# A change to a kernel

A Trainium2 kernel in raw Bass. Each change is traced through the code before it is run; then its result is given, and at the end why.

## The inputs

From the reference program:

~~~python
kernel_name = 'mk_adaln_d1_jaxref_r4_93bb07'
~~~

The reference program's inputs, by name, type and shape:

~~~text
L0_attn_x: float32 [4, 1024, 256]
L0_attn_Wq: float32 [256, 256]
L0_attn_Wk: float32 [256, 256]
L0_attn_Wv: float32 [256, 256]
L0_attn_Wo: float32 [256, 256]
L0_ffn_gate_w: float32 [16, 256]
L0_ffn_w_gate: float32 [16, 256, 128]
L0_ffn_w_up: float32 [16, 256, 128]
L0_ffn_w_down: float32 [16, 128, 256]
L0_ffn_ws_gate: float32 [256, 128]
L0_ffn_ws_up: float32 [256, 128]
L0_ffn_ws_down: float32 [128, 256]
L0_c: float32 [4, 256]
L0_wmod: float32 [256, 1536]
~~~

## The kernel

This version passes the check below. Parts that the changes do not touch are left out, as marked.

~~~python
from contextlib import ExitStack
import concourse.bass as bass
from concourse import mybir
ALU = mybir.AluOpType
ACT = mybir.ActivationFunctionType
AX = mybir.AxisListType
F32 = mybir.dt.float32
BF16 = mybir.dt.bfloat16
I32 = mybir.dt.int32
U32 = mybir.dt.uint32
ds = bass.ds
SP, PE = mybir.EngineType.SP, mybir.EngineType.PE
P = 128
MASKED = -1e30
# ... lines 15 to 21 stand in the diff
    NE, _, M = w_gate.shape
    H, SINKS, WINDOW = 16, 4, 128
    DH = D // H
    SCALE = DH ** -0.5
    TOPK, ROUTE_SCALE = 2, 2.5
    C = D // P
    CH = H // C
    HG = H // 4
    TPB = T // P
    TILES = B * TPB
    GROUP = 4
    GPB = TPB // GROUP
    CAP = B * T // P + 1
# ... lines 35 to 47 stand in the diff
        def sb(name, shape, dt=F32):
            return ctx.enter_context(nc.sbuf_tensor(name, shape, dt))
        def sem(name):
            return ctx.enter_context(nc.semaphore(name))
        slots = nc.dram_tensor("slots", (ROWS, DX), F32, kind="Internal").ap()
        ys = nc.dram_tensor("ys", (TOPK * B * T + NPAD * P, D), F32, kind="Internal").ap()
        mod_rows_out = nc.dram_tensor("mod_rows_out", (B, 4 * D), F32, kind="Internal").ap()
        bank = [ctx.enter_context(nc.psum_tensor(f"bank{i}", [P, 512], F32)) for i in range(8)]
        ident = sb("ident", [P, P])
        ident_b = sb("ident_b", [P, P], BF16)
        before_b = sb("before_b", [P, P], BF16)
        ones_b = sb("ones_b", [P, P], BF16)
# ... lines 60 to 65 left out
        expert_row = sb("expert_row", [P, NE])
# ... lines 67 to 71 left out
        h_flat = h_sb[:].rearrange("p j d -> p (j d)")
# ... lines 73 to 85 left out
        w_gu = sb("w_gu", [P, NE * C * 2 * M])
# ... lines 87 to 92 left out
        wmod_flat = wmod_sb[:].rearrange("p c n -> p (c n)")
        kt_bd = wmod_flat[:, 0:H * P].rearrange("p (c i n) -> p c i n", c=C, i=CH)
        mod_col = sb("mod_col", [P, 2 * C * B])
        GA, SB_, CB, GB = range(4)
# ... lines 97 to 104 left out
        xs = sb("xs", [P, TILES * D])
# ... lines 106 to 146 left out
        sg = sb("sg", [P, UNROLL, M])
        act_sb = sb("act_sb", [P, UNROLL, M])
        act_t = sb("act_t", [P, UNROLL, P])
        logit = sb("logit", [P, TPB, NE])
        top_v = sb("top_v", [P, TPB, 8])
        top_i = sb("top_i", [P, TPB, 8], U32)
        top_if = sb("top_if", [P, GROUP, TOPK])
# ... lines 154 to 160 stand in the diff
        slot_i = sb("slot_i", [P, TOPK, TPB], I32)
        val_all = sb("val_all", [P, TOPK, TILES])
        e_neg = sb("e_neg", [P, TOPK * TILES])
# ... lines 164 to 183 stand in the diff
        xt = p_flat[:, 0:UNROLL * DX].rearrange("p (k d) -> p k d", d=DX)
# ... lines 185 to 194 stand in the diff
        col_ready mod_out mod_in sm_gate_ps sm_gate_sb
        sm_veps sm_rs sm_xnr sm_chain sm_hr sm_proj sm_vps sm_kqr sm_vr sm_log sm_sub sm_exp sm_ptp sm_ptr
        sm_ops sm_or sm_otp sm_otr sm_out sm_done
        at_ch at_xn at_xnt at_h at_q at_k at_v at_qs at_ks at_vs at_log at_sub
        at_exp at_pt at_pts at_o at_on at_ot at_ots at_out at_x
# ... lines 200 to 216 stand in the diff
            return mod_bc[:, ds(b * (4 * D) + kind * D, n * D)]
        class Chain:
            def __init__(self, eng, s, i=0, per=0, at=0):
                self.eng, self.s, self.i, self.per, self.n = eng, s, i, per, at
            def done(self, ins, alone=False):
                ins.then_inc(self.s, 1)
                self.n += 1
                wait = wait_apart if alone else type(self.eng).wait_ge
                wait(self.eng, self.s, self.i * self.per + self.n)
        def wait_apart(eng, s, value):
            eng.wait_ge(s, value)
            if not isinstance(value, int):
                eng.sem_inc(S["waited_apart"], 1)
        def pad_rows(j):
            return pads[:, 2 * j:2 * j + DX]
        def pad_experts(eng, engine, first):
            rows = nc.values_load_multi_w_load_instructions(
                misc[0:1, first:first + NE // 2], (engine,), min_val=0, max_val=ROWS - P,
                skip_runtime_bounds_check_because="a count of at most all tokens, on its expert's first row")[1]
# ... lines 236 to 242 stand in the diff
            return nc.values_load_multi_w_load_instructions(
                tab[0:1, ds(first, n)], (engine,), min_val=0, max_val=top,
                skip_runtime_bounds_check_because="the experts' numbers and tiles are clamped where the table is made")[1]
        block = ctx.enter_context(nc.Block())
        @block.sync
        def _(sp):
# ... lines 249 to 259 left out
            for b in range(B):
                dst = xs[:, b * TPB * D:(b + 1) * TPB * D].rearrange("p (j d) -> p j d", d=D)
                sp.dma_start(dst, x[b].rearrange("(j p) d -> p j d", p=P)).then_inc(ld_x[b], 16)
                if b == 0:
                    sp.dma_start(w_route[:, :, NE:NE + M], chunks(ws_gate)).then_inc(S["ld_ws"], 16)
                    sp.dma_start(w_route[:, :, NE + M:NR], chunks(ws_up)).then_inc(S["ld_ws"], 16)
# ... lines 266 to 269 left out
            for b in range(B):
                sp.dma_start(mod_bc[:, b * 4 * D:(b + 1) * 4 * D],
                             mod_rows_out[b:b + 1, :].to_broadcast([P, 4 * D])).then_inc(S["mod_in"], 16)
            sp.wait_ge(S["sm_done"], 1)
            for b in range(B):
                sp.wait_ge(ld_x[b], 16)
# ... lines 276 to 278 left out
            gu = w_gu[:].rearrange("p (c e m) -> p e c m", c=C, m=2 * M)
            for n, w in enumerate((w_gate, w_up)):
                for c in range(C):
                    sp.dma_start(gu[:, :, c, n * M:(n + 1) * M],
# ... lines 283 to 285 left out
            sp.wait_ge(S["const"], N_CONST)
            for s in range(SPARE):
                r = (NE * CAP + s) * P
                sp.dma_start(slots[r:r + P, :], pad_rows(NE + s)).then_inc(S["pad_dmas"], 16)
            sp.wait_ge(S["tables"], 1)
            pad_experts(sp, SP, 0)
            sp.wait_ge(S["tables"], 2)
            last4, fours = tile_count(sp)
            sp.wait_ge(S["pad_dmas"], 16 * (SPARE + NE))
            for s in scattered:
# ... lines 296 to 301 stand in the diff
                    rows = table(SP, TABLE + t, UNROLL, ROWS - P)
                if n > 0:
# ... lines 304 to 309 stand in the diff
                for k in range(UNROLL):
                    wait_apart(sp, ex_tr_ps[k], n)
                    wait_apart(sp, row_ready[k], n)
                    load(rows[k], k)
# ... lines 314 to 342 stand in the diff
            c.done(pool.memset(ident[:], 0.0))
            c.done(pool.affine_select(out=ident[:], in_=ident[:], pattern=[[-1, P]], compare_op=ALU.not_equal,
                                        fill=1.0, base=0, channel_multiplier=1))
            c.done(pool.memset(minus_half[:], -0.5))
            c.done(pool.memset(head_block[:], 1.0))
            c.done(pool.affine_select(out=head_block[:], in_=head_block[:], pattern=[[-SINKS, H]],
                                      compare_op=ALU.is_ge, fill=0.0, base=0, channel_multiplier=1))
            c.done(pool.affine_select(out=head_block[:], in_=head_block[:], pattern=[[SINKS, H]],
                                      compare_op=ALU.is_ge, fill=0.0, base=SINKS - 1, channel_multiplier=-1))
            c.done(pool.memset(own_rows[:], 1.0))
            c.done(pool.affine_select(out=own_rows[:], in_=own_rows[:], pattern=[[-DH, CH]],
                                      compare_op=ALU.is_ge, fill=0.0, base=0, channel_multiplier=1))
            c.done(pool.affine_select(out=own_rows[:], in_=own_rows[:], pattern=[[DH, CH]],
                                      compare_op=ALU.is_ge, fill=0.0, base=DH - 1, channel_multiplier=-1))
            c.done(pool.tensor_copy(ident_b[:], ident[:]))
            c.done(pool.memset(small_mask_b[:], 0.0))
            c.done(pool.affine_select(out=small_mask_b[:], in_=small_mask_b[:],
                                      pattern=[[-SINKS, B], [0, H], [-1, SINKS]], compare_op=ALU.is_ge,
                                      fill=MASKED, base=0, channel_multiplier=1))
            c.done(pool.affine_select(out=small_mask_b[:], in_=small_mask_b[:],
                                      pattern=[[SINKS, B], [0, H], [0, SINKS]], compare_op=ALU.is_ge,
# ... lines 364 to 368 left out
            c.done(pool.affine_select(out=causal_b[:], in_=causal_b[:], pattern=[[-1, P]], compare_op=ALU.is_ge,
                                      fill=MASKED, base=0, channel_multiplier=1))
            c.done(pool.memset(pick_rows[:], 0.0))
            c.done(pool.affine_select(out=pick_rows[:], in_=pick_rows[:], pattern=[[-1, B], [0, SINKS]],
                                      compare_op=ALU.not_equal, fill=1.0, base=0, channel_multiplier=1))
            c.done(pool.memset(before_b[:], 0.0))
            c.done(pool.affine_select(out=before_b[:], in_=before_b[:], pattern=[[-1, P]], compare_op=ALU.is_ge,
                                      fill=1.0, base=0, channel_multiplier=1))
            c.done(pool.memset(ones_b[:], 1.0))
            c.done(pool.memset(v_aug[:], 1.0))
            c.done(pool.memset(counted_b[:], 0.0))
            c.done(pool.memset(pads[:, 0:D], 0.0))
            c.done(pool.memset(pads[:, D:], -1.0))
            c.done(pool.iota(token2[:], pattern=[[2 * P, TILES]], base=0, channel_multiplier=2,
                             allow_small_or_imprecise_dtypes=True))
            c.done(pool.iota(pads[:, D::2], pattern=[[P, NPAD]], base=TOPK * B * T - 1, channel_multiplier=1,
                             allow_small_or_imprecise_dtypes=True))
            c.done(pool.memset(ones_row[:], 1.0))
            c.done(pool.iota(expert_no[:], pattern=[[1, NE]], base=0, channel_multiplier=0,
# ... lines 388 to 397 stand in the diff
                pool.tensor_tensor(rstd[:, r], veps[:, r], minus_half[:, r], ALU.pow).then_inc(S["ln_rstd"], 1)
            def scatter(j):
                for k in range(TOPK):
# ... lines 401 to 411 left out
            for b in range(B):
                rsqrt(b, 1, NORMED[1])
                if b > 0:
                    pool.wait_ge(S["slots_ready"], b * GPB)
# ... lines 416 to 418 left out
                pool.tensor_tensor(wsd_gated[:], wsd_sb[:], mbc(b, GB), ALU.mult).then_inc(S["wsd_ready"], 1)
                if b > 0:
                    scatter(GROUP + 2)
                    scatter(GROUP + 3)
# ... lines 423 to 425 left out
                pool.wait_ge(S["slots_ready"], b * GPB + 1)
# ... lines 427 to 430 left out
            pool.wait_ge(S["slots_ready"], B * GPB)
            for j in range(GROUP, TPB):
                scatter(j)
            pool.wait_ge(S["tables"], 2)
            last4, fours = tile_count(pool)
# ... lines 436 to 453 stand in the diff
            act.dma_start(wmod_sb[:], w_mod.rearrange("(c p) n -> p c n", p=P)).then_inc(S["ld_wmod"], 16)
            for b in range(B):
# ... lines 456 to 464 left out
            act.activation(sm_p[:], sm_p[:], ACT.Exp, scale=SCALE).then_inc(S["sm_exp"], 1)
# ... lines 466 to 469 left out
            act.wait_ge(S["const"], N_CONST)
# ... lines 471 to 480 left out
            def at_exp(b, g):
                act.wait_ge(S["at_sub"], b * (HG + 1) + g + 1)
                if g == HG:
                    act.activation(p_sink[:], p_sink[:], ACT.Exp, scale=SCALE).then_inc(S["at_exp"], 1)
# ... lines 485 to 497 left out
            def second_keys(b, heads):
                for i in heads:
                    last = act.activation(kt_bd[:, 1, i, :], bank[4][:, 2 * P:3 * P], ACT.Copy,
                                          scale=own_rows[:, i:i + 1])
# ... lines 502 to 553 left out
            act.wait_ge(S["tables"], 1)
            pad_experts(act, mybir.EngineType.Activation, NE // 2)
            act.activation(e_neg[:], val_all[:].rearrange("p k t -> p (k t)"), ACT.Exp, scale=-1.0)\
                .then_inc(S["e_ready"], 1)
            act.activation(silu_first[:], ones_row[0:1, 0:1], ACT.Silu)
            act.wait_ge(S["tables"], 2)
            last4, fours = tile_count(act)
            def ex_h(k, n):
                act.wait_ge(ex_tr_ps[k], n)
                copy(ht[:, k, :, :].rearrange("p c n -> p (c n)"), bank[k % 2][:, 0:D]).then_inc(ex_ht[k], 1)
            def ex_weights(k, e):
                copy(w_now[:, k % 2, :, :], w_gu[:].rearrange("p (c n) -> p c n", c=C)[:, :, ds(e, 2 * M)])\
                    .then_inc(ex_w[k], 1)
# ... lines 567 to 572 stand in the diff
            ex_weights(0, e[0])
            ex_h(0, 1)
            for t in range(SURE):
                k, n = t % UNROLL, t // UNROLL + 1
                if k == UNROLL - 1:
                    e = table(ACTE, t + 1, UNROLL, (NE - 1) * 2 * M)
# ... lines 579 to 584 stand in the diff
                for k in range(UNROLL - 1):
                    ex_weights(k + 1, e[k])
                    ex_h(k + 1, n)
                    ex_s(k, n)
# ... lines 589 to 602 stand in the diff
            def transpose(o, i):
                n = i.shape[0]
                return nc.tensor.transpose(o, i, ident[0:n, 0:n])
# ... lines 606 to 617 left out
            for s in range(2 * C):
                for k in range(C):
                    last = mm(bank[2][:, s * B:(s + 1) * B], wmod_sb[:, k, s * P:(s + 1) * P], cond_t[:, k, :],
# ... lines 621 to 653 left out
            pe.wait_ge(S["const"], N_CONST)
# ... lines 655 to 752 left out
            def gate_up(b, j, first=False):
# ... lines 754 to 757 left out
                for k in range(C):
                    last = mm(bank[1][:, 0:NR], ht[:, (j - 1) % UNROLL, k, :], w_route[:, k, :],
# ... lines 760 to 766 left out
            def down(b, j, first=False):
# ... lines 768 to 770 left out
                if not first or j >= 4:
                    pe.wait_ge(S["y_added"], b * TPB + j - 3)
                if j == 2 or j == GROUP + 2:
                    pe.wait_ge(S["rank_read"], b * GPB + j // GROUP)
                mm(bank[3][:, 0:D], act_t[:, (j - 3) % UNROLL, :], wsd_gated[:], start=True, stop=True)\
# ... lines 776 to 785 stand in the diff
                for i in range(GROUP - 1):
                    last = mm(bank[3][:, D + (i + 1) * NE:D + GROUP * NE], ones_b[:],
                              mask_b[:, i:i + 1, :].to_broadcast([P, GROUP - 1 - i, NE]), start=False,
                              stop=(i == GROUP - 2), skip_group_check=True)
# ... lines 790 to 850 left out
            down(B, 0)
            act_tr(B, 1)
# ... lines 853 to 860 stand in the diff
            def ex_tr(k, n):
                pe.wait_ge(xt_in[k], n * 16)
# ... lines 863 to 865 left out
            def ex_gu(k, n):
                pe.wait_ge(ex_ht[k], n)
                for half in range(2):
                    for c in range(C):
                        last = mm(bank[2 + k % 2][:, half * P:(half + 1) * P],
                                  w_now[:, k % 2, c, half * M:(half + 1) * M],
                                  ht[:, k, c, :], start=(c == 0), stop=(c == C - 1))
                last.then_inc(ex_gu_ps[k], 1)
            def ex_dn(k, e, n):
                pe.wait_ge(ex_act_sb[k], n)
                mm(bank[6 + k % 2][:, 0:D], act_t[:, k, :], w_dn[:, ds(e, D)], start=True, stop=True)\
                    .then_inc(ex_y_ps[k], 1)
            e = table(PE, 0, UNROLL, (NE - 1) * 2 * M)
            ex_tr(0, 1)
            for t in range(SURE):
                k, n = t % UNROLL, t // UNROLL + 1
                ex_tr((k + 1) % UNROLL, n if k < UNROLL - 1 else n + 1)
                ex_gu(k, n)
                if t >= 1:
                    ex_dn((k - 1) % UNROLL, e[(k - 1) % UNROLL], n if k >= 1 else n - 1)
                if k == 0 and t > 0:
                    e = table(PE, t, UNROLL, (NE - 1) * 2 * M)
            with pe.Fori(SURE // UNROLL, fours) as u:
                e = table(PE, u * UNROLL - 1, UNROLL + 1, (NE - 1) * 2 * M)
# ... lines 890 to 894 left out
            e = table(PE, last4 * UNROLL + UNROLL - 1, 1, (NE - 1) * 2 * M)
            ex_dn(UNROLL - 1, e[0], fours)
        @block.vector
        def _(dve):
# ... lines 899 to 901 left out
            def at_norm(b, at):
                at.done(v.bn_stats(at_stats[:], xcols(b * TPB + TPB - 1)), alone=True)
                at.done(v.bn_aggr(at_mv[:], at_stats[:]))
                v.tensor_scalar(at_rs[:, 0:1], at_mv[:, 1:2], EPS, None, ALU.add).then_inc(S["ln_veps"], 1)
            def at_xn(b):
                dve.wait_ge(S["ln_rstd"], norm_no(b, "a"))
                v.tensor_scalar(at_xn_sb[:], xcols(b * TPB + TPB - 1), at_mv[:, 0:1], at_rs[:, 1:2], ALU.subtract,
                                ALU.mult).then_inc(S["at_xn"], 1)
            def at_modulate(b):
                dve.wait_ge(S["at_xnt"], b + 1)
                for k in range(C):
                    v.tensor_scalar(at_ht[:, k, :], bank[7][:, k * P:(k + 1) * P],
                                    mod_col[:, ds(b + (C + k) * B, 1)], mod_col[:, ds(b + k * B, 1)],
                                    ALU.mult, ALU.add).then_inc(S["at_h"], 1)
            def at_keys(b):
                dve.wait_ge(S["at_k"], b + 1)
                v.tensor_tensor(kt_bd[:, 0, :, :], bank[5][:, 0:P].unsqueeze(1).to_broadcast([P, CH, P]),
                                own_rows[:].unsqueeze(2).to_broadcast([P, CH, P]), ALU.mult).then_inc(S["at_ks"], 1)
# ... lines 920 to 922 left out
            def at_less_max(b, g, at):
# ... lines 924 to 927 left out
                v.tensor_scalar(less_max[:, hs], m_all[:, hs], -SCALE, None, ALU.mult).then_inc(S["at_sub"], 1)
# ... lines 929 to 937 left out
            def at_add(b, at):
# ... lines 939 to 941 left out
                v.tensor_tensor(tail, tail, o_g[:], ALU.add).then_inc(S["at_x"], 1)
            def norm_stats(b, n, ln):
                r = range(TPB)[NORMED[n]]
                for j in r:
                    v.bn_stats(st[:, j, :], xcols(b * TPB + j)).then_inc(S["ln_ch"], 1)
# ... lines 947 to 954 left out
            def h_tile(b, j, first):
                dve.wait_ge(S["ln_rstd"], norm_no(b, 0 if j < 2 else 1 if j < TPB - 1 else 2))
                v.scalar_tensor_tensor(centred[:, j % 2, :], xcols(b * TPB + j), mv[:, j, 0:1], mbc(b, CB),
                                       ALU.subtract, ALU.mult).then_inc(S["h_cent"], 1)
                if not first:
                    dve.wait_ge(scattered[j // 2], b * (2 * 16 * TOPK))
                wait_apart(dve, S["h_cent"], b * TPB + j + 1)
                v.scalar_tensor_tensor(h_sb[:, j, 0:D], centred[:, j % 2, :], rstd[:, j:j + 1], mbc(b, SB_),
                                       ALU.mult, ALU.add).then_inc(S["h_ready"], 1)
            def activation(b, j):
                k = (j - 1) % TPB
                dve.wait_ge(S["tanh_ready"], b * TPB + j)
                v.scalar_tensor_tensor(act_sb[:, k % UNROLL, :], sg[:, k % UNROLL, :], 1.0, bank[1][:, NE + M:NR],
                                       ALU.add, ALU.mult).then_inc(S["act_ch"], 1)
                v.tensor_scalar(logit[:, k, :], bank[1][:, 0:NE], SATURATED, None, ALU.min)\
                    .then_inc(S["lg_ready"], 1)
                wait_apart(dve, S["act_ch"], b * TPB + j)
                v.scalar_tensor_tensor(act_sb[:, k % UNROLL, :], bank[1][:, NE:NE + M], 0.5,
                                       act_sb[:, k % UNROLL, :], ALU.mult, ALU.mult).then_inc(S["act_ready"], 1)
                wait_apart(dve, S["lg_ready"], b * TPB + j)
                v.max(top_v[:, k, :], logit[:, k, :]).then_inc(S["top_ch"], 1)
                wait_apart(dve, S["top_ch"], b * (2 * TPB) + 2 * j - 1)
                v.max_index(top_i[:, k, :], top_v[:, k, :], logit[:, k, :]).then_inc(S["top_ch"], 1)
            def add_y(b, j):
                dve.wait_ge(S["y_ps"], b * TPB + j - 2)
                x = xcols(b * TPB + j - 3)
                v.tensor_tensor(x, x, bank[3][:, 0:D], ALU.add).then_inc(S["y_added"], 1)
            def chosen(b, j):
                first = b * TPB + j - GROUP
                g = 1 if j == 0 else 0
                r = slice(g * GROUP, (g + 1) * GROUP)
                rt = Chain(dve, S["rt_ch"], b, GPB * RT_CH, -g * RT_CH)
                dve.wait_ge(S["top_ch"], b * (2 * TPB) + 2 * j)
                v.tensor_copy(val_all[:, :, ds(first, GROUP)], top_v[:, r, 0:TOPK].rearrange("p t k -> p k t"))\
                    .then_inc(S["rt_ch"], 1)
                rt.n += 1
                rt.done(v.tensor_copy(top_if[:], top_i[:, r, 0:TOPK]))
                for n in range(TOPK):
                    rt.done(v.tensor_tensor(hot[:, n, :, :], expert_no[:].unsqueeze(1).to_broadcast([P, GROUP, NE]),
                                            top_if[:, :, n:n + 1].to_broadcast([P, GROUP, NE]), ALU.is_equal))
                for col, src in ((D, token2[:, ds(first, GROUP)]), (D + 1, top_if[:, :, 0])):
                    v.tensor_copy(h_sb[:, r, col], src).then_inc(S["rt_ch"], 1)
                    rt.n += 1
                v.tensor_tensor(mask_b[:], hot[:, 0, :, :], hot[:, 1, :, :], ALU.add).then_inc(S["masks"], 1)
                dve.wait_ge(S["masks"], b * GPB + 1 - g)
                rt.done(v.tensor_reduce(mask_sum[:], mask_b[:].rearrange("p t e -> p e t"), AX.X, ALU.add))
# ... lines 1001 to 1008 stand in the diff
                wait_apart(dve, S["y_ps"], b * TPB + j - 2)
                v.tensor_tensor(place[:], bank[3][:, D:D + GROUP * NE].rearrange("p (t e) -> p t e", e=NE),
                                expert_row[:].unsqueeze(1).to_broadcast([P, GROUP, NE]), ALU.add)\
# ... lines 1012 to 1014 left out
            def placed(b, j, rt):
                g = 1 if j == 1 else 0
                dve.wait_ge(S["rank_read"], b * GPB + 1 - g)
                for n in range(TOPK):
                    rt.done(v.tensor_tensor(at_place[:, n, :, :], place[:], hot[:, n, :, :], ALU.mult))
                rt.done(v.tensor_reduce(slot_f[:], at_place[:], AX.X, ALU.add))
                r = slice(g * GROUP, (g + 1) * GROUP)
# ... lines 1022 to 1026 left out
            v.tensor_scalar(sm_rstd[:, 0:1], sm_mv[:, 1:2], EPS, None, ALU.add).then_inc(S["sm_veps"], 1)
# ... lines 1028 to 1036 left out
            for k in range(C):
                view = bank[0][:, k * 2 * NB:(k + 1) * 2 * NB].rearrange("p (n b i) -> p n b i", n=2, b=B)
                for b in range(B):
                    v.tensor_scalar(sm_h[:, k, :, b, :], view[:, :, b, :],
                                    mod_col[:, (C + k) * B + b:(C + k) * B + b + 1],
                                    mod_col[:, k * B + b:k * B + b + 1], ALU.mult, ALU.add).then_inc(S["sm_hr"], 1)
# ... lines 1043 to 1064 left out
            dve.wait_ge(S["const"], N_CONST)
# ... lines 1066 to 1073 left out
            dve.wait_ge(S["const"], N_CONST)
# ... lines 1075 to 1091 left out
            dve.wait_ge(ld_x[0], 16)
            at, ln = Chain(dve, S["at_ch"]), Chain(dve, S["ln_ch"])
# ... lines 1094 to 1105 left out
            v.tensor_tensor(sm_x1, sm_x1, sm_q, ALU.add).then_inc(S["sm_done"], 1)
            dve.wait_ge(S["mod_in"], 16 * B)
            dve.wait_ge(S["ld_ws"], 48)
            for b in range(B):
# ... lines 1110 to 1115 left out
                if not first:
                    rt = chosen(b, 0)
# ... lines 1118 to 1144 left out
                if b + 1 < B:
                    dve.wait_ge(ld_x[b + 1], 16)
                    at_norm(b + 1, at)
                    norm_stats(b + 1, 0, ln)
                rt = chosen(b, 4)
# ... lines 1150 to 1160 left out
                placed(b, 5, rt)
# ... lines 1162 to 1173 left out
            rt = chosen(B, 0)
            ranked(B, 1, rt)
            placed(B, 1, rt)
# ... lines 1177 to 1215 stand in the diff
                dve.wait_ge(ex_silu[k], n)
                v.tensor_tensor(act_t[:, k, :], bank[2 + k % 2][:, P:2 * P], sg[:, k, :], ALU.mult)\
                    .then_inc(ex_act_sb[k], 1)
            def ex_y(k, n, stored):
                dve.wait_ge(ex_y_ps[k], n)
                if stored is not None:
                    dve.wait_ge(y_out[k], stored * 16)
                v.tensor_copy(y_sb[:, k, :], bank[6 + k % 2][:, 0:D]).then_inc(ex_y_sb[k], 1)
            def rows(t, col, k, n):
# ... lines 1225 to 1236 stand in the diff
                    wait_apart(dve, y_out[k], u * 16)
                    rows(u * UNROLL + k, SURE + k, k, n)
                    ex_y((k - 2) % UNROLL, n if k >= 2 else u, u if k >= 2 else u - 1)
# ... lines 1240 to 1254 stand in the diff
        "L0_ffn_w_up", "L0_ffn_w_down", "L0_ffn_ws_gate", "L0_ffn_ws_up", "L0_ffn_ws_down", "L0_c", "L0_wmod"]
_OUTS = [((4, 1024, 256), "float32")]
def kernel(**inputs):
# ... lines 1258 to 1272 left out
    got = tuple(r.results[0][f"out_{i}_dram"] for i in range(len(_OUTS)))
    return got[0]
~~~

## The check

Each version is built for the chip and then run in the instruction-level simulator with its race detector on. The run must end, and the outputs must be finite and agree with the reference within bounds. A version can fail by a data race, a semaphore race, a deadlock, NaN or inf, wrong values, a read of memory that it has not written, or a refusal by the build. The simulator fills memory that was never written with NaN and refuses most reads of bytes that still belong to an earlier tile.

## Change 1, to the kernel above

~~~diff
--- before.py
+++ after.py
@@ -15,7 +15,6 @@
 EPS = 1e-5
 SATURATED = 16.6355
 UNROLL = 4
-SPARE = 2 * UNROLL
 def bass_adaln_attention_moe(nc, x, wq, wk, wv, wo, gate_w, w_gate, w_up, w_down, ws_gate, ws_up,
                              ws_down, cond, w_mod, out):
     B, T, D = x.shape
@@ -35,13 +34,18 @@
     MAX_TILES = (B * T * TOPK - NE) // P + NE
     MAX_TILES += -MAX_TILES % UNROLL
     MIN_TILES = B * T * TOPK // P
+    SURE = MIN_TILES + UNROLL
+    SPARE = SURE + 2 * UNROLL - MIN_TILES
     TABLE = MAX_TILES + UNROLL
     ROWS = (NE * CAP + SPARE) * P
     NB = B * SINKS
     DA = DH + 1
     DX = D + 2
     NPAD = NE + SPARE
-    SURE = MIN_TILES - UNROLL
+    HALVES = B * GPB
+    SEG = HALVES * NE
+    PER_HALF = GROUP * P * TOPK // P
+    ROUND = 2.0 ** 23
     NR = NE + 2 * M
     assert WINDOW == P and D == 2 * P and M == P and H * SINKS == 64
     with ExitStack() as ctx:
@@ -154,7 +158,7 @@
         hot = sb("hot", [P, TOPK, GROUP, NE])
         mask_b = sb("mask_b", [P, GROUP, NE], BF16)
         mask_sum = sb("mask_sum", [P, NE])
-        counted_b = sb("counted_b", [P, 2, NE], BF16)
+        counted_b = sb("counted_b", [P, HALVES + 1, NE], BF16)
         place = sb("place", [P, GROUP, NE])
         at_place = sb("at_place", [P, TOPK, GROUP, NE])
         slot_f = sb("slot_f", [P, TOPK, GROUP])
@@ -164,20 +168,22 @@
         score = sb("score", [P, TOPK, TILES])
         total = sb("total", [P, TILES])
         w_tok = sb("w_tok", [P, TOPK * TILES])
-        steps_no = sb("steps_no", [P, TABLE])
-        row_no = sb("row_no", [P, CAP - 1])
-        n_e = sb("n_e", [P, NE])
-        over = sb("over", [P, NE, CAP - 1])
-        nt_e = sb("nt_e", [P, NE])
-        ones_row = sb("ones_row", [P, NE])
-        end_e = sb("end_e", [P, NE])
+        tile_no = sb("tile_no", [P, 1])
+        ones_row = sb("ones_row", [P, SEG])
+        seg_step = sb("seg_step", [P, SEG])
         tile_e = sb("tile_e", [P, TABLE])
-        jump = sb("jump", [1, NE])
-        past = wmod_flat[:, 0:TABLE * NE].rearrange("p (t e) -> p t e", e=NE)
-        past_jump = wmod_flat[0:1, TABLE * NE:2 * TABLE * NE].rearrange("p (t e) -> p t e", e=NE)
-        past_rows = sb("past_rows", [1, TABLE])
-        n_over = sb("n_over", [1, MAX_TILES // UNROLL])
-        n_fours = sb("n_fours", [1, 1])
+        table_mem = [wmod_flat[:, n * 2 * P:n * 2 * P + 2 * P] for n in range(6)]
+        seg_c = table_mem[0][:, 0:SEG]
+        seg_k = table_mem[1][:, 0:NE + SEG]
+        seg_n = table_mem[2][:, 0:SEG]
+        seg_end = table_mem[3][:, 0:SEG]
+        seg_at = table_mem[4][:, 0:SEG + 1]
+        seg_sel = table_mem[5].rearrange("p (n s) -> p n s", n=2)
+        seg_jump = table_mem[0][:, SEG:2 * SEG]
+        seg_sum = sb("seg_sum", [P, 2])
+        seg_val = sb("seg_val", [P, 2])
+        seg_diag = sb("seg_diag", [P, 2, P], BF16)
+        n_fours = sb("n_fours", [1, 2])
         silu_first = sb("silu_first", [1, 1])
         tab = sb("tab", [1, 2 * TABLE], I32)
         misc = sb("misc", [1, NE + 1], I32)
@@ -185,10 +191,21 @@
         pt_flat = pt_win[:].rearrange("p h n -> p (h n)")
         y_sb = pt_flat[:, 0:UNROLL * D].rearrange("p (k d) -> p k d", d=D)
         row_i = sb("row_i", [P, SURE + UNROLL], I32)
-        QUAD = 4
-        RING = NE * C * 2 * M // (QUAD * TOPK * D)
-        LAST_QUAD = TILES - QUAD
-        got = w_gu[:].rearrange("p (t n d) -> p t n d", n=TOPK, d=D)
+        PAIR = 2
+        PAIRS = TILES // PAIR
+        AHEAD = 2 * (HALVES - 2)
+        got_mem = [h_flat[:, n * 1024:(n + 1) * 1024] for n in range(2)]
+        got_mem += [wmod_flat[:, n * 1024:(n + 1) * 1024] for n in range(3)] + [pt_flat[:, 1024:2048]]
+        RING = len(got_mem)
+        got_mem = [got_mem[p % RING] for p in range(AHEAD)]
+        got_mem += [w_gu[:, n * 1024:(n + 1) * 1024] for n in range(PAIRS - AHEAD)]
+        got_pair = [m.rearrange("p (t n d) -> p t n d", t=PAIR, n=TOPK) for m in got_mem]
+        def half_loaded(h):
+            return (h + 1) * PER_HALF + NE
+        def weigh_at(t):
+            d, odd = divmod(t - half_loaded(0) - 2 * PAIR, 2)
+            return d if d >= 0 and not odd and d < TILES else None
+        HEAD = sum(weigh_at(t) is not None for t in range(SURE))
         names = """
         ld_cond ld_wmod ld_small ld_wqk ld_wv ld_ws ld_exp x_small pad_dmas
         const setup_t cond_ready mod_ps mod_rows mod_ready col_ps
@@ -200,17 +217,20 @@
         ln_ch ln_veps ln_rstd h_cent h_ready wsd_ready
         tr_ps tr_sb gu_ps tanh_ready act_ch act_ready aps_ready act_t_sb y_ps y_added lg_ready top_ch rt_ch masks rank_ps
         rank_read slots_ready
-        cnt_ps tb tables waited_apart e_ready part_ready both_ready gated_ready out_ready saved
+        cnt_ps seg_ready seg_ps tb tables waited_apart e_ready part_ready both_ready gated_ready out_ready saved
         """.split()
         S = {n: sem(n) for n in names}
         ld_x = [sem(f"ld_x{b}") for b in range(B)]
         (xt_in, ex_tr_ps, ex_ht, ex_gu_ps, ex_silu, ex_act_sb, ex_w, ex_y_ps, ex_y_sb, row_ready,
-         y_out, got_in) = [
+         y_out) = [
             [sem(f"{n}{k}") for k in range(UNROLL)] for n in """
             xt_in ex_tr_ps ex_ht ex_gu_ps ex_silu ex_act_sb ex_w ex_y_ps ex_y_sb row_ready
-            y_out got_in""".split()]
+            y_out""".split()]
         scattered = [sem(f"scattered{j}") for j in range(0, TPB, 2)]
-        got_last = ld_x
+        got_in = [sem(f"got_in{r}") for r in range(RING)]
+        got_last = ld_x[0:PAIR]
+        def got(d, n):
+            return got_pair[d // PAIR][:, d % PAIR, n, :]
         def xcols(t):
             return xs[:, ds(t * D, D)]
         def mbc(b, kind, n=1):
@@ -236,7 +256,7 @@
             for j, row in enumerate(rows):
                 eng.dma_start(slots[ds(row, P), :], pad_rows(first + j)).then_inc(S["pad_dmas"], 16)
         def tile_count(eng):
-            last4 = eng.value_load(misc[0:1, NE:NE + 1], min_val=MIN_TILES // UNROLL - 1,
+            last4 = eng.value_load(misc[0:1, NE:NE + 1], min_val=SURE // UNROLL,
                                    max_val=MAX_TILES // UNROLL - 1)
             return last4, eng.snap(last4 + 1)
         def table(engine, first, n, top):
@@ -296,6 +316,18 @@
                 sp.wait_ge(s, 2 * 16 * TOPK * B)
             def load(row, k):
                 sp.dma_start(xt[:, k, :], slots[ds(row, P), :]).then_inc(xt_in[k], 16)
+            def load_rows(p):
+                t = p * PAIR
+                sp.dma_start(got_pair[p], ys[t * TOPK * P:(t + PAIR) * TOPK * P, :]
+                             .rearrange("(t p n) d -> p t n d", t=PAIR, n=TOPK)).then_inc(got_in[p % RING], 16)
+            def save(t, n):
+                sp.wait_ge(S["out_ready"], t + n)
+                b, j = divmod(t, TPB)
+                sp.dma_start(out[b, j * P:(j + n) * P, :].rearrange("(t p) d -> p t d", p=P),
+                             xs[:, t * D:(t + n) * D].rearrange("p (t d) -> p t d", d=D)).then_inc(S["saved"], 16)
+            def half_done(h):
+                for k in range(UNROLL):
+                    sp.wait_ge(y_out[k], half_loaded(h) // UNROLL * 16)
             for t in range(SURE + UNROLL):
                 k, n = t % UNROLL, t // UNROLL
                 if k == 0:
@@ -304,6 +336,18 @@
                     sp.wait_ge(ex_tr_ps[k], n)
                     sp.wait_ge(row_ready[k], n)
                 load(rows[k], k)
+                h, at = divmod(t - half_loaded(0), PER_HALF)
+                if 0 <= h < HALVES - 3 and at < 2:
+                    if at == 0:
+                        half_done(h)
+                    load_rows(2 * h + at)
+                h = h - 2
+                if h >= 0 and at == 0:
+                    save(h * GROUP, GROUP)
+            h = HALVES - 3
+            half_done(h)
+            load_rows(2 * h)
+            load_rows(2 * h + 1)
             with sp.Fori(SURE // UNROLL, fours) as u:
                 rows = table(SP, u * UNROLL + TABLE + UNROLL, UNROLL, ROWS - P)
                 n = sp.snap(u + 1)
@@ -314,29 +358,18 @@
             for k in range(UNROLL):
                 wait_apart(sp, y_out[k], fours * 16)
                 wait_apart(sp, xt_in[k], fours * 16 + 16)
-            def load_rows(t, n):
-                at = t % (RING * QUAD)
-                sp.dma_start(got[:, at:at + n, :, :],
-                             ys[t * TOPK * P:(t + n) * TOPK * P, :].rearrange("(t p n) d -> p t n d", t=n, n=TOPK))\
-                    .then_inc(got_in[t // QUAD % RING] if n == QUAD else got_last[t - LAST_QUAD], 16)
-            def save(t, n):
-                sp.wait_ge(S["out_ready"], t + n)
-                b, j = divmod(t, TPB)
-                sp.dma_start(out[b, j * P:(j + n) * P, :].rearrange("(t p) d -> p t d", p=P),
-                             xs[:, t * D:(t + n) * D].rearrange("p (t d) -> p t d", d=D)).then_inc(S["saved"], 16)
-            for q in range(RING):
-                load_rows(q * QUAD, QUAD)
-            for t in range(0, LAST_QUAD, QUAD):
-                save(t, QUAD)
-                ahead = t + RING * QUAD
-                if ahead < LAST_QUAD:
-                    load_rows(ahead, QUAD)
-                elif ahead == LAST_QUAD:
-                    for i in range(QUAD):
-                        load_rows(ahead + i, 1)
-            for t in range(LAST_QUAD, TILES):
+            for p in range(AHEAD, PAIRS - 1):
+                load_rows(p)
+            p = PAIRS - 1
+            for i in range(PAIR):
+                t = p * PAIR + i
+                sp.dma_start(got_pair[p][:, i], ys[t * TOPK * P:(t + 1) * TOPK * P, :]
+                             .rearrange("(p n) d -> p n d", n=TOPK)).then_inc(got_last[i], 16)
+            for t in range(HALVES // 2 * GROUP - GROUP, TILES - GROUP, GROUP):
+                save(t, GROUP)
+            for t in range(TILES - GROUP, TILES):
                 save(t, 1)
-            sp.wait_ge(S["saved"], 16 * (LAST_QUAD // QUAD + QUAD))
+            sp.wait_ge(S["saved"], 16 * (HALVES - 1 + GROUP))
         @block.gpsimd
         def _(pool):
             c = Chain(pool, S["const"])
@@ -388,10 +421,10 @@
                              allow_small_or_imprecise_dtypes=True))
             c.done(pool.iota(expert_row[:], pattern=[[CAP * P, NE]], base=0, channel_multiplier=0,
                              allow_small_or_imprecise_dtypes=True))
-            c.done(pool.iota(steps_no[:], pattern=[[1, TABLE]], base=0, channel_multiplier=0,
+            c.done(pool.iota(tile_no[:], pattern=[[0, 1]], base=0, channel_multiplier=1,
                              allow_small_or_imprecise_dtypes=True))
-            c.done(pool.iota(row_no[:], pattern=[[P, CAP - 1]], base=0, channel_multiplier=0,
-                             allow_small_or_imprecise_dtypes=True))
+            c.done(pool.memset(seg_step[:], 1.0))
+            c.done(pool.memset(seg_step[:, NE - 1:SEG - 1:NE], 1.0 - NE))
             assert c.n == N_CONST
             def rsqrt(b, n, r):
                 pool.wait_ge(S["ln_veps"], norm_no(b, n))
@@ -436,18 +469,22 @@
             def put(t, k):
                 pool.indirect_dma_start(out=ys, out_offset=bass.IndirectOffsetOnAxis(ap=row_i[:, t:t + 1], axis=0),
                                         in_=y_sb[:, k, :], in_offset=None).then_inc(y_out[k], 16)
+            def add_out(d):
+                pool.wait_ge(S["gated_ready"], d + 1)
+                pool.tensor_tensor(xcols(d), xcols(d), got(d, 0), ALU.add).then_inc(S["out_ready"], 1)
             for t in range(SURE):
                 pool.wait_ge(ex_y_sb[t % UNROLL], t // UNROLL + 1)
                 put(t, t % UNROLL)
+                d = weigh_at(t - 2)
+                if d is not None:
+                    add_out(d)
             with pool.Fori(SURE // UNROLL, fours) as u:
                 n = pool.snap(u + 1)
                 for k in range(UNROLL):
                     wait_apart(pool, ex_y_sb[k], n)
                     put(SURE + k, k)
-            for t in range(TILES):
-                pool.wait_ge(S["gated_ready"], t + 1)
-                pool.tensor_tensor(xcols(t), xcols(t), got[:, t % (RING * QUAD), 0, :], ALU.add)\
-                    .then_inc(S["out_ready"], 1)
+            for d in range(sum(weigh_at(t - 2) is not None for t in range(SURE)), TILES):
+                add_out(d)
         @block.scalar
         def _(act):
             copy = lambda o, i: act.activation(o, i, ACT.Copy)
@@ -567,6 +604,16 @@
             def ex_s(k, n):
                 act.wait_ge(ex_gu_ps[k], n)
                 act.activation(sg[:, k, :], bank[2 + k % 2][:, 0:P], ACT.Silu).then_inc(ex_silu[k], 1)
+            def weigh(d):
+                p, i = divmod(d, PAIR)
+                if p < PAIRS - 1:
+                    act.wait_ge(got_in[p % RING], 16 * (p // RING + 1))
+                else:
+                    act.wait_ge(got_last[i], 2 * 16)
+                if d >= 2:
+                    act.wait_ge(S["both_ready"], d - 1)
+                act.activation(bank[4 + d % 2][:, 0:D], got(d, 0), ACT.Copy, scale=w_tok[:, d:d + 1])\
+                    .then_inc(S["part_ready"], 1)
             act.wait_ge(S["ld_exp"], 16 * (2 * C + 1))
             ACTE = mybir.EngineType.Activation
             e = table(ACTE, 0, UNROLL, (NE - 1) * 2 * M)
@@ -579,6 +626,9 @@
                 ex_weights((k + 1) % UNROLL, e[(k + 1) % UNROLL])
                 ex_h((k + 1) % UNROLL, n if k < UNROLL - 1 else n + 1)
                 ex_s(k, n)
+                d = weigh_at(t)
+                if d is not None:
+                    weigh(d)
             with act.Fori(SURE // UNROLL, fours) as u:
                 e = table(ACTE, u * UNROLL + 1, UNROLL, (NE - 1) * 2 * M)
                 n = act.snap(u + 1)
@@ -589,14 +639,8 @@
                 ex_weights(0, e[UNROLL - 1])
                 ex_h(0, n + 1)
                 ex_s(UNROLL - 1, n)
-            for t in range(TILES):
-                q, k = t // QUAD, t % (RING * QUAD)
-                if t < LAST_QUAD:
-                    act.wait_ge(got_in[q % RING], 16 * (q // RING + 1))
-                else:
-                    act.wait_ge(got_last[t - LAST_QUAD], 2 * 16)
-                act.activation(got[:, k, 0, :], got[:, k, 0, :], ACT.Copy, scale=w_tok[:, t:t + 1])\
-                    .then_inc(S["part_ready"], 1)
+            for d in range(HEAD, TILES):
+                weigh(d)
         @block.tensor
         def _(pe):
             mm = nc.tensor.matmul
@@ -776,10 +820,11 @@
                     .then_inc(S["y_ps"], 1)
             def rank(b, j):
                 g = 1 if j == 1 else 0
-                pe.wait_ge(S["masks"], b * GPB + 1 - g)
+                half = b * GPB - g
+                pe.wait_ge(S["masks"], half + 1)
                 pe.wait_ge(S["y_added"], b * TPB + j - 3)
                 o = bank[3][:, D:D + GROUP * NE]
-                mm(o, ones_b[:], counted_b[:, g, :].unsqueeze(1).to_broadcast([P, GROUP, NE]), start=True,
+                mm(o, ones_b[:], counted_b[:, half, :].unsqueeze(1).to_broadcast([P, GROUP, NE]), start=True,
                    stop=False, skip_group_check=True)
                 last = mm(o, before_b[:], mask_b[:].rearrange("p t e -> p (t e)"), start=False, stop=False,
                           skip_group_check=True)
@@ -853,8 +898,12 @@
             rank(B, 1)
             down(B, 1)
             pe.wait_ge(S["rt_ch"], RT_CH * GPB * B - AFTER_COUNTED)
-            mm(bank[0][:, 0:NE], ones_b[:], counted_b[:, 0, :], start=True, stop=True).then_inc(S["cnt_ps"], 1)
+            mm(bank[0][:, 0:SEG], ones_b[:], counted_b[:, 1:, :].rearrange("p l e -> p (l e)"), start=True, stop=True)\
+                .then_inc(S["cnt_ps"], 1)
             down(B, 2)
+            pe.wait_ge(S["seg_ready"], 1)
+            mm(bank[4][:, 0:2 * P], ones_b[:], seg_diag[:].rearrange("p n t -> p (n t)"), start=True, stop=True)\
+                .then_inc(S["seg_ps"], 1)
             pe.wait_ge(S["tables"], 2)
             pe.wait_ge(S["ld_exp"], 16 * (2 * C + 1))
             last4, fours = tile_count(pe)
@@ -1001,8 +1050,9 @@
                 return rt
             def ranked(b, j, rt):
                 g = 1 if j == 1 else 0
+                half = b * GPB - g
                 def count():
-                    rt.done(v.tensor_tensor(counted_b[:, 1 - g, :], counted_b[:, g, :], mask_sum[:], ALU.add))
+                    rt.done(v.tensor_tensor(counted_b[:, half + 1, :], counted_b[:, half, :], mask_sum[:], ALU.add))
                 if b == B:
                     count()
                 dve.wait_ge(S["rank_ps"], b * GPB + 1 - g)
@@ -1177,39 +1227,57 @@
             dve.wait_ge(S["cnt_ps"], 1)
             dve.wait_ge(S["slots_ready"], B * GPB)
             tb = Chain(dve, S["tb"])
-            tb.done(v.tensor_copy(n_e[:], bank[0][:, 0:NE]))
-            v.tensor_tensor(misc[:, 0:NE], n_e[0:1, :], expert_row[0:1, :], ALU.add).then_inc(S["tables"], 1)
+            v.tensor_tensor(misc[:, 0:NE], bank[0][0:1, SEG - NE:SEG], expert_row[0:1, :], ALU.add)\
+                .then_inc(S["tables"], 1)
+            v.memset(seg_k[:, 0:NE], 0.0).then_inc(S["tb"], 1)
+            tb.n += 1
+            tb.done(v.tensor_scalar(seg_c, bank[0][:, 0:SEG], 1.0 / P, (P - 1) / (2.0 * P), ALU.mult, ALU.add))
+            tb.done(v.tensor_scalar(seg_c, seg_c, ROUND, None, ALU.add))
+            tb.done(v.tensor_scalar(seg_k[:, NE:], seg_c, -ROUND, None, ALU.add))
+            tb.done(v.tensor_tensor(seg_n, seg_k[:, NE:], seg_k[:, 0:SEG], ALU.subtract))
+            tb.done(v.tensor_tensor_scan(seg_end, ones_row[:], seg_n, 0.0, ALU.mult, ALU.add))
+            v.tensor_scalar(seg_at[:, SEG:], seg_end[:, SEG - 1:], -1.0, None, ALU.mult).then_inc(S["tb"], 1)
+            tb.n += 1
+            tb.done(v.tensor_tensor(seg_at[:, 0:SEG], seg_k[:, NE:], seg_end, ALU.subtract))
+            v.scalar_tensor_tensor(seg_sel[:, 0, :], seg_end, tile_no[:], seg_step[:], ALU.is_le, ALU.mult)\
+                .then_inc(S["tb"], 1)
+            tb.n += 1
+            tb.done(v.tensor_tensor(seg_jump, seg_at[:, 1:], seg_at[:, 0:SEG], ALU.subtract))
+            tb.done(v.scalar_tensor_tensor(seg_sel[:, 1, :], seg_end, tile_no[:], seg_jump, ALU.is_le, ALU.mult))
+            tb.done(v.tensor_reduce(seg_sum[:], seg_sel, AX.X, ALU.add))
+            v.tensor_copy(seg_val[:, 0:1], seg_sum[:, 0:1]).then_inc(S["tb"], 1)
+            tb.n += 1
+            tb.done(v.scalar_tensor_tensor(seg_val[:, 1:2], seg_sum[:, 1:2], tile_no[:], seg_at[:, 0:1], ALU.add,
+                                           ALU.add))
+            v.tensor_tensor(seg_diag[:], ident[:].unsqueeze(1).to_broadcast([P, 2, P]),
+                            seg_val[:].unsqueeze(2).to_broadcast([P, 2, P]), ALU.mult).then_inc(S["seg_ready"], 1)
+            tb.done(v.tensor_scalar(n_fours[:, 0:1], seg_end[0:1, SEG - 1:], 1.0 / UNROLL, -2.5 / UNROLL, ALU.mult,
+                                    ALU.add))
+            tb.done(v.tensor_scalar(n_fours[:, 1:2], n_fours[:, 0:1], ROUND, None, ALU.add))
+            tb.done(v.tensor_scalar(misc[:, NE:NE + 1], n_fours[:, 1:2], -ROUND, float(SURE // UNROLL), ALU.add,
+                                    ALU.max))
             add_y(B, 1)
-            tb.done(v.tensor_tensor(over[:], n_e[:].unsqueeze(2).to_broadcast([P, NE, CAP - 1]),
-                                    row_no[:].unsqueeze(1).to_broadcast([P, NE, CAP - 1]), ALU.is_gt))
-            tb.done(v.tensor_reduce(nt_e[:], over[:], AX.X, ALU.add))
-            tb.done(v.tensor_tensor_scan(end_e[:], ones_row[:], nt_e[:], 0.0, ALU.mult, ALU.add))
-            tb.done(v.tensor_scalar(jump[:], nt_e[0:1, :], -float(P), float(CAP * P), ALU.mult, ALU.add))
-            tb.done(v.tensor_tensor(past, steps_no[:].unsqueeze(2).to_broadcast([P, TABLE, NE]),
-                                    end_e[:].unsqueeze(1).to_broadcast([P, TABLE, NE]), ALU.is_ge))
-            tb.done(v.tensor_tensor(past_jump, past[0:1, :, :], jump[:].unsqueeze(1).to_broadcast([1, TABLE, NE]),
-                                    ALU.mult))
-            tb.done(v.tensor_reduce(past_rows[:], past_jump, AX.X, ALU.add))
-            tb.done(v.tensor_reduce(tile_e[:], past, AX.X, ALU.add))
-            tb.done(v.tensor_tensor(n_over[:], end_e[0:1, NE - 1:NE].to_broadcast([1, MAX_TILES // UNROLL]),
-                                    steps_no[0:1, 0:MAX_TILES:UNROLL], ALU.is_gt))
-            tb.done(v.tensor_scalar(tile_e[:], tile_e[:], float(NE - 1), None, ALU.min))
-            tb.done(v.tensor_reduce(n_fours[:], n_over[:], AX.X, ALU.add))
-            tb.done(v.tensor_scalar(tab[:, 0:TABLE], tile_e[0:1, :], float(2 * M), None, ALU.mult))
-            tb.done(v.scalar_tensor_tensor(tab[:, TABLE:2 * TABLE], steps_no[0:1, :], float(P), past_rows[:], ALU.mult,
-                                           ALU.add))
+            dve.wait_ge(S["seg_ps"], 1)
+            tb.done(v.tensor_copy(tile_e[:], bank[4][:, 0:TABLE]))
+            v.tensor_scalar(tab[:, 0:TABLE], bank[4][0:1, 0:TABLE], NE - 1.0, 2.0 * M, ALU.min, ALU.mult)\
+                .then_inc(S["tb"], 1)
+            tb.n += 1
+            tb.done(v.scalar_tensor_tensor(seg_n[0:1, 0:TABLE], tile_e[0:1, :], float(CAP),
+                                           bank[4][0:1, P:P + TABLE], ALU.mult, ALU.add))
+            v.tensor_scalar(tab[:, TABLE:2 * TABLE], seg_n[0:1, 0:TABLE], float(P), None, ALU.mult)\
+                .then_inc(S["tables"], 1)
             add_y(B, 2)
-            v.tensor_scalar(misc[:, NE:NE + 1], n_fours[:], -1.0, None, ALU.add).then_inc(S["tables"], 1)
-            dve.wait_ge(S["e_ready"], 1)
-            sc = score[:].rearrange("p k t -> p (k t)")
-            tb.done(v.tensor_scalar(e_neg[:], e_neg[:], 1.0, None, ALU.add))
-            tb.done(v.reciprocal(sc, e_neg[:]))
-            tb.done(v.tensor_tensor(total[:], score[:, 0, :], score[:, 1, :], ALU.add))
-            tb.done(v.tensor_scalar(total[:], total[:], 1e-20, None, ALU.add))
-            tb.done(v.reciprocal(total[:], total[:]))
-            for n in range(TOPK):
-                tb.done(v.scalar_tensor_tensor(w_tok[:, n * TILES:(n + 1) * TILES], score[:, n, :], ROUTE_SCALE,
-                                              total[:], ALU.mult, ALU.mult))
+            def token_weights():
+                dve.wait_ge(S["e_ready"], 1)
+                sc = score[:].rearrange("p k t -> p (k t)")
+                tb.done(v.tensor_scalar(e_neg[:], e_neg[:], 1.0, None, ALU.add))
+                tb.done(v.reciprocal(sc, e_neg[:]))
+                tb.done(v.tensor_tensor(total[:], score[:, 0, :], score[:, 1, :], ALU.add))
+                tb.done(v.tensor_scalar(total[:], total[:], 1e-20, None, ALU.add))
+                tb.done(v.reciprocal(total[:], total[:]))
+                for n in range(TOPK):
+                    tb.done(v.scalar_tensor_tensor(w_tok[:, n * TILES:(n + 1) * TILES], score[:, n, :], ROUTE_SCALE,
+                                                  total[:], ALU.mult, ALU.mult))
             dve.wait_ge(S["tables"], 2)
             last4, fours = tile_count(dve)
             def ex_act(k, n):
@@ -1225,12 +1293,26 @@
                 dve.wait_ge(xt_in[k], n * 16)
                 v.scalar_tensor_tensor(row_i[:, col:col + 1], xt[:, k, D + 1:DX], tile_e[:, ds(t, 1)],
                                        xt[:, k, D:D + 1], ALU.not_equal, ALU.add).then_inc(row_ready[k], 1)
+            def both(d):
+                dve.wait_ge(S["part_ready"], d + 1)
+                v.scalar_tensor_tensor(bank[4 + d % 2][:, D:2 * D], got(d, 1), w_tok[:, d + TILES:d + TILES + 1],
+                                       bank[4 + d % 2][:, 0:D], ALU.mult, ALU.add).then_inc(S["both_ready"], 1)
+            def gated(d):
+                dve.wait_ge(S["both_ready"], d + 1)
+                v.tensor_tensor(got(d, 0), bank[4 + d % 2][:, D:2 * D], mbc(d // TPB, GB), ALU.mult)\
+                    .then_inc(S["gated_ready"], 1)
             for t in range(SURE):
                 k, n = t % UNROLL, t // UNROLL + 1
                 rows(t, t, k, n)
                 if t >= 2:
                     ex_y((t - 2) % UNROLL, (t - 2) // UNROLL + 1, (t - 2) // UNROLL if t - 2 >= UNROLL else None)
                 ex_act(k, n)
+                if weigh_at(t) is not None:
+                    both(weigh_at(t))
+                if weigh_at(t - 1) is not None:
+                    gated(weigh_at(t - 1))
+                if t == UNROLL:
+                    token_weights()
             with dve.Fori(SURE // UNROLL, fours) as u:
                 n = dve.snap(u + 1)
                 for k in range(UNROLL):
@@ -1240,15 +1322,10 @@
                     ex_act(k, n)
             ex_y(UNROLL - 2, fours, last4)
             ex_y(UNROLL - 1, fours, last4)
-            for t in range(TILES):
-                k = t % (RING * QUAD)
-                dve.wait_ge(S["part_ready"], t + 1)
-                v.scalar_tensor_tensor(got[:, k, 1, :], got[:, k, 1, :], w_tok[:, t + TILES:t + TILES + 1],
-                                       got[:, k, 0, :], ALU.mult, ALU.add).then_inc(S["both_ready"], 1)
-                dve.wait_ge(S["both_ready"], t + 1)
-                v.tensor_tensor(got[:, k, 0, :], got[:, k, 1, :], mbc(t // TPB, GB), ALU.mult)\
-                    .then_inc(S["gated_ready"], 1)
-N_CONST = 31
+            for d in range(HEAD, TILES):
+                both(d)
+                gated(d)
+N_CONST = 32
 RT_CH = 11
 AFTER_COUNTED = 3
 _INS = ["L0_attn_x", "L0_attn_Wq", "L0_attn_Wk", "L0_attn_Wv", "L0_attn_Wo", "L0_ffn_gate_w", "L0_ffn_w_gate",
~~~

### Trace

1. The diff in order.
 - `SPARE` is redefined, and `SURE` becomes MIN_TILES + UNROLL.
 - `counted_b` grows to `HALVES + 1` columns of experts.
 - The table buffers become `seg_*` views of `wmod_flat`, plus `seg_diag`, `seg_val`, `seg_sum`.
 - `got` becomes pairs in `h_flat`, `wmod_flat`, `pt_flat` and `w_gu`. `got_in` has RING semaphores; `seg_ready` and `seg_ps` are new.
 - SP gets `load_rows`, `save`, `half_done` inside its tile loop.
 - Pool gets new constants and `add_out` between puts.
 - ACT gets `weigh`, writing banks 4 and 5.
 - PE ranks by `half`, counts all halves into bank 0 and multiplies `seg_diag` into bank 4.
 - DVE builds the segment tables and runs `both`, `gated` and `token_weights` within the expert loop. `N_CONST` becomes 32.

2. Numbers. From `_OUTS`, B=4, T=1024, D=256, so TPB=8, TILES=32, GPB=2, HALVES=8. `seg_sel` splits 256 columns in two, and its halves must match SEG = 8·NE, so NE=16 and SEG=128. Then CAP=33, MIN_TILES=64, MAX_TILES=80, SURE=68, SPARE=12, TABLE=84, PER_HALF=8, PAIRS=16, AHEAD=12, RING=6. `half_loaded(h)` is 24, 32, 40, 48, 56, 64 for h=0..5.

3. Constants. Two iotas go (`steps_no`, `row_no`); one iota and two memsets of `seg_step` come. 31 − 2 + 3 = 32, which agrees with `N_CONST = 32`.

4. Is the segment arithmetic right? `seg_c` computes c/128 + 127/256 and rounds by adding 2^23: c=0 gives 0, c=1 gives 1, c=128 gives 1, c=129 gives 2, a ceiling. `seg_at[s]` = k[s] − end[s], and t + at[s] is the tile's index within its expert. Past the end, `seg_at[:, SEG:]` = −end gives t − end, and `seg_step` sums to 121 − 7·15 = 16 = NE, so the row is in the spare area. Values stay below 256, exact in the BF16 `seg_diag`. `n_fours`: end=64 gives 15.375, so 15; end=65 gives 15.625, so 16; end=69 gives 17. No ties arise.

5. Spare tiles: last4 is at least 17, so the runtime loop runs at least u=17 and loads tiles to 75. With end=64 the spare index is 11, below SPARE=12. It fits exactly.

6. Operand legality. `both` reads one SBUF tensor and one PSUM tensor and writes FP32 to PSUM; `gated` reads one PSUM tensor. The Trainium skill's PSUM page allows at most one PSUM tensor input for a VectorE instruction, and 4-byte writes. Pool's `add_out` reads only SBUF. The two new matmuls write 128 and 256 columns, within one bank.

7. Does reuse of `got` memory overwrite unread pairs? Pair 6 takes pair 0's memory at t=48. `save(0, 4)` at t=40 waits `out_ready` ≥ 4, so pairs 0 and 1 are consumed. Pairs 8 and 9 at t=56 and t=57 follow `save(4, 4)`, which waits for 8. Pairs 10 and 11 follow the save at t=64, which waits for 16. Those lines cover the reuse.

8. Does SP's new wait inside the loading loop stop something it depends on? SP's loop does `load(rows[k], k)` for tile t, then `h, at = divmod(t - half_loaded(0), PER_HALF)`. At t=24, h=0 and at=0, so `half_done(0)` runs. Tiles 0..24 have then been issued; tile 25 is issued only in the next iteration.

9. `half_done(0)` waits `y_out[k]` ≥ 24//4·16 = 96 for all four k. For k=3 this counts six puts: tiles 3, 7, 11, 15, 19, 23. So tile 23 must have been put. Pool's `put(23)` follows `pool.wait_ge(ex_y_sb[3], 6)`, which only `ex_y` for tile 23 can raise to 6.

10. Where is `ex_y` for tile 23 on DVE? The loop is `rows(t, t, k, n)`, then `if t >= 2: ex_y((t - 2) % UNROLL, ...)`. Tile 23 is handled at t=25, after `rows(25, 25, 1, 7)`. That function executes `dve.wait_ge(xt_in[k], n * 16)`, that is `xt_in[1]` ≥ 112.

11. Who can raise `xt_in[1]` to 112? Only SP's `load`. With SP held at t=24, loads for k=1 are tiles 1, 5, 9, 13, 17, 21: six, so 96. The seventh is tile 25, behind `half_done(0)` in SP's program order. Could another queue issue it? `load` is called only in the SP block. Could `ex_y(23)` run before `rows(25)`? DVE executes its stream in order and the wait blocks it.

12. The cycle: SP waits for `y_out[3]` at 96; Pool waits for `ex_y_sb[3]` at 6; DVE's `ex_y` for tile 23 stands behind its wait for `xt_in[1]` at 112; SP alone supplies that. For k=2, tile 22's `ex_y` is at t=24 and needs tile 24, which was loaded, so `y_out[2]` is met. Only k=3 is short, by one tile. No timing enters; every schedule stops here. In the old code SP waited for `y_out` only after all loads.

13. Remaining places. In the tail, `weigh(d)` waits `both_ready` ≥ d−1, which does not cover `gated(d-2)` reading the same PSUM bank at columns D:2D while ACT writes 0:D. That is a possible bank conflict, but it lies after the expert loop. Within the loop, `ex_act(t-2)`, the PE's `ex_dn(t-2)` and then `ex_gu(t)` order it. The size of `pt_win` is in left-out lines.

14. Weighing: the cycle at SP t=24 is certain and precedes any weighted pair, so it is met before the possible tail conflict. The build checks traced show no refusal. The forecast is a hang, with SP in `half_done(0)`.

Verdict before the run: it deadlocks (chance of passing: 4 in 100).

### Result

The version failed with a data race.

~~~text
PsumBankConflict: PSUM bank conflict (core 0): PE WRITE(bank3) and the earlier DVE READ(bank3) both use PSUM bank 3, partitions 0-31, and nothing orders them: the earlier instruction is DVE instruction #608 and engine PE is only synchronized with DVE instructions through #607.
Prior Instruction I-6355 : DVE TensorTensor wait:S[y_ps]>=32 out=[dt.float32@xs_set+7936:[[8192, 128], [1, 256]]] in=[dt.float32@xs_set+7936:[[8192, 128], [1, 256]], dt.float32@bank3_set:[[512, 128], [1, 256]]] op=AluOpType.add  update:S[y_added]++1
Current Instruction I-4031 :  PE Matmult wait:S[ex_ht1]>=1 out=[dt.float32@bank3_set:[[512, 128], [1, 128]]] in=[dt.float32@ht_set+256:[[1024, 128], [1, 128]], dt.float32@w_now_set+512:[[1024, 128], [1, 128]]] start_tensor_calc=True stop_tensor_calc=False tile_size=(128, 128) tile_position=(0, 0) 
~~~

## Trying a fix

DVE #608 is `add_y(B, 2)`: it waits `y_ps` >= 32 and reads bank 3. PE's write is `ex_gu(1, 1)`, waiting `ex_ht1`. Previously `add_y(B, 2)` preceded the second `tables` increment; the change puts that increment on `tab`, #607, before the read, so PE's `tables` wait misses it. The add must precede the increment; `seg_ps` already proves `down(B, 2)` issued earlier.

Later printed faults: steps 8 to 12's cycle, SP stopping at t=24 before loading tile 25, needs one tile's delay. Step 13's tail conflict needs `gated_ready`: `both_ready` omits the same bank's second read. In-loop saves start at tiles 0, 4, 8 and 12, yet the tail restarts at 12: twelve `saved` increments against eleven waited, and an unordered second write.

~~~diff
--- before.py
+++ after.py
@@ -337,5 +337,5 @@
                     sp.wait_ge(row_ready[k], n)
                 load(rows[k], k)
-                h, at = divmod(t - half_loaded(0), PER_HALF)
+                h, at = divmod(t - half_loaded(0) - 1, PER_HALF)
                 if 0 <= h < HALVES - 3 and at < 2:
                     if at == 0:
@@ -366,5 +366,5 @@
                 sp.dma_start(got_pair[p][:, i], ys[t * TOPK * P:(t + 1) * TOPK * P, :]
                              .rearrange("(p n) d -> p n d", n=TOPK)).then_inc(got_last[i], 16)
-            for t in range(HALVES // 2 * GROUP - GROUP, TILES - GROUP, GROUP):
+            for t in range(HALVES // 2 * GROUP, TILES - GROUP, GROUP):
                 save(t, GROUP)
             for t in range(TILES - GROUP, TILES):
@@ -612,5 +612,5 @@
                     act.wait_ge(got_last[i], 2 * 16)
                 if d >= 2:
-                    act.wait_ge(S["both_ready"], d - 1)
+                    act.wait_ge(S["gated_ready"], d - 1)
                 act.activation(bank[4 + d % 2][:, 0:D], got(d, 0), ACT.Copy, scale=w_tok[:, d:d + 1])\
                     .then_inc(S["part_ready"], 1)
@@ -1265,7 +1265,7 @@
             tb.done(v.scalar_tensor_tensor(seg_n[0:1, 0:TABLE], tile_e[0:1, :], float(CAP),
                                            bank[4][0:1, P:P + TABLE], ALU.mult, ALU.add))
+            add_y(B, 2)
             v.tensor_scalar(tab[:, TABLE:2 * TABLE], seg_n[0:1, 0:TABLE], float(P), None, ALU.mult)\
                 .then_inc(S["tables"], 1)
-            add_y(B, 2)
             def token_weights():
                 dve.wait_ge(S["e_ready"], 1)
~~~

The second `tables` increment now follows the bank 3 read. At t=25 SP has loaded the tile that `rows(25)` needs, so tile 23 can be put; the later halves in the loop keep the same distance, and pair 0 is requested before `weigh(0)` at t=28. `gated(d-2)` precedes `weigh(d)` in program progress, so that wait closes no cycle. Saves now total 4+3+4=11. Left-out lines, and how the detector sees indirect writes to `ys` beside early reads, remain risks. Chance of passing: 66 in 100.

The patched version passed the check.

The run confirms that the four hunks together pass in the simulator; none was tested alone, and the patched version was not run on a chip. The patch cures the named race. It holds all waiters on the second `tables` increment behind the add, though only PE needed that. "The add must precede the increment" is too strong: a PE wait for `y_added` ≥ 32 before bank 3's rewrite would also serve.

## Why change 1 failed

Change 1 lets PE pass its `tables` wait without the last `add_y`. Before it, that add stood ahead of the second increment and was covered. PE's later waits before the rewrite, `ex_ht[1]` among them, do not supply it, and the first `ex_dn`, which waits for DVE, is issued later.

The rule comes from the message and the Trainium skill's PSUM page: a TensorE write and a VectorE read of one bank and quadrant, overlapping, raise a collision and spoil the read. A chip has no order here either and would be harmed if they overlapped. How likely that is was not run.

The other hunks rest on the code alone. A wait must not stand ahead of the work that its own satisfaction needs. Two DMAs that write the same bytes of `out` need a wait between them, and sharing SP's queue gives none.

The trace in hindsight. Step 14, "precedes any weighted pair", ranked the hang first against the tail conflict only. No step visited bank 3 or the moved `tables` increment, although step 1 listed the table rebuild. Listing what that increment used to follow on DVE would have shown `add_y(B, 2)` falling behind it, with bank 3 rewritten at t=1, long before t=24. The false step is step 14's forecast that the run ends in the hang: the race is reported first.

The cycle of steps 8 to 12 recounts correctly but was not reached in the failing run. In the patched version `half_done(0)` comes at t=25, after tile 25's load, so the cycle is gone.

Step 13's tail conflict also stands in the failing code and was not reached. The patched version's `gated_ready` wait covers it. Step 7 read the save at t=64 as cover for reuse, but did not compare it with the tail range, which saved tiles 12 to 15 again.

To carry over. When an increment that other engines wait on is moved earlier in its engine's order, list the accesses that it used to follow. For each, check that the conflicting accesses of the waiting engines are still ordered after it, by this increment or by another wait: the same bytes in SBUF or DRAM, the same bank and quadrant in PSUM. Rank faults by the earliest place in the program at which each is met.
